# A change to a kernel

A Trainium2 kernel in raw Bass. Each change is traced through the code before it is run; then its result is given, and at the end why.

## The inputs

From the reference program:

~~~python
kernel_name = 'mk_early_fusion_embed_d1_tok_img768_r4_630dcc'
~~~

The reference program's inputs, by name, type and shape:

~~~text
x: float32 [16, 3, 128, 128]
x_txt: int32 [16, 128]
L0_tok_ln_weight: float32 [3840]
L0_tok_ln_bias: float32 [3840]
L0_tok_proj_weight: float32 [192, 3840]
L0_tok_proj_bias: float32 [192]
L0_txt_wte: float32 [50257, 192]
L0_txt_W_proj: float32 [512, 192]
L0_txt_ln_w: float32 [192]
L0_txt_ln_b: float32 [192]
L0_txt_W_val: float32 [512, 192]
L0_txt_W_out: float32 [192, 512]
L0_txt_trace0: float32 [8, 64, 64]
L0_attn_qkv_w: float32 [576, 192]
L0_attn_proj_w: float32 [192, 192]
L0_attn_proj_b: float32 [192]
L0_attn_rand_matrix: float32 [12, 16, 32]
L0_ffn_weight_t: int8 [192, 192]
L0_ffn_bias: float32 [192]
~~~

## The kernel

This version passes the check below. Parts that the changes do not touch are left out, as marked.

~~~python
from contextlib import ExitStack
import concourse.bass as bass
from concourse import mybir
ALU = mybir.AluOpType
ACT = mybir.ActivationFunctionType
AX = mybir.AxisListType
F32 = mybir.dt.float32
BF16 = mybir.dt.bfloat16
I32 = mybir.dt.int32
I8 = mybir.dt.int8
B, CH, IMG = 16, 3, 128
PATCH = 16
NW = IMG // PATCH
WIN = PATCH + 2
ROWS = CH * WIN
PIX = ROWS * WIN
PCH = -(-PIX // 128)
PK = PATCH * PATCH * 5 * CH
SEQ = 128
SPB = 8
TT = SEQ // SPB
D = 192
DA, DB = 128, D - 128
NHT, DT = 8, 64
HT = NHT * DT
NH, DH, M = 12, 16, 32
G = 3
HG = NH // G
GD, GM = HG * DH, HG * M
GO = GD + HG
NP = NW * NW
KB = PK // 8
ZB = PATCH // 2 * CH * WIN
TOK = NP + SEQ
PAIRS = B // 2
PT = 2 * TOK
EPS = 1e-5
ATT_EPS = 1e-12
ACT_SCALE = 0.02
EFF_SCALE = 0.02 * 0.01
LR, DECAY = 0.1, 0.99
MAGIC = 1.5 * 2.0 ** 23
def early_fusion_embed(nc, x, x_txt, ln_weight, ln_bias, proj_weight, proj_bias, wte, W_proj, ln_w, ln_b,
                       W_val, W_out, trace0, qkv_w, att_proj_w, att_proj_b, rand_matrix, ffn_w, ffn_b, out):
    with ExitStack() as ctx:
        def sb(name, shape, dt=F32):
            return ctx.enter_context(nc.sbuf_tensor(name, shape, dt))
        def sem(name):
            return ctx.enter_context(nc.semaphore(name))
        bank = [ctx.enter_context(nc.psum_tensor(f"bank{i}", [128, 512], F32)) for i in range(8)]
        ident = sb("ident", [128, 128])
        identb = sb("identb", [128, 128], BF16)
        ones = sb("ones", [128, 128])
        half = sb("half", [128, 16])
# ... lines 55 to 61 left out
        wvoT_a, wvoT_b = sb("wvoT_a", [DA, 2 * D]), sb("wvoT_b", [DB + 1, 2 * D])
        headmask = sb("headmask", [128, GD])
        rnd = sb("rnd", [128, G, M])
        bdq, bdk = sb("bdq", [128, G, GM]), sb("bdk", [128, G, GM])
        ffn8_a, ffn8_b = sb("ffn8_a", [DA, D // 4], I32), sb("ffn8_b", [DB, D // 4], I32)
        ffnw_a, ffnw_b = sb("ffnw_a", [DA, D], BF16), sb("ffnw_b", [DB + 1, D], BF16)
        fbias = sb("fbias", [128, D])
# ... lines 69 to 73 left out
        rows = sb("rows", [128, (TT + 2) * D + TT * (D + 1)])
        tok = rows[:, 0:(TT + 2) * D].rearrange("p (t d) -> p t d", d=D)
        xh = rows[:, (TT + 2) * D:(TT + 2) * D + TT * (D + 1)].rearrange("p (t d) -> p t d", d=D + 1)
        H = rows[:, 0:PAIRS * 3 * D].rearrange("p (t d) -> p t d", d=D)
# ... lines 78 to 94 left out
        mult = sb("mult", [128, PIX])
# ... lines 96 to 122 left out
        xn = cut(128, 3 * D).rearrange("p (t d) -> p t d", t=3)
        xT_a, xT_b = cut(DA, PT), cut(DB + 1, PT)
        Sq = cut(128, G * PT).rearrange("p (g n) -> p g n", g=G)
        Sk = cut(128, G * PT).rearrange("p (g n) -> p g n", g=G)
        qf = cut(128, G * PT).rearrange("p (g n) -> p g n", g=G)
        kf = cut(128, 3 * G * GM).rearrange("p (t n) -> p t n", t=3)
        vt = cut(128, 2 * G * (GD + 1)).rearrange("p (i g n) -> p i g n", i=2, g=G)
        vp = cut(128, 2 * G * (GD + 1)).rearrange("p (g i n) -> p g i n", g=G, i=2)
        kvm = cut(128, 2 * G * GO).rearrange("p (g i n) -> p g i n", g=G, i=2)
        rden = cut(128, 3 * NH).rearrange("p (t g h) -> p t g h", t=3, g=G)
        orow = cut(128, 3 * D).rearrange("p (t d) -> p t d", t=3)
        oT_a, oT_b = cut(DA, PT), cut(DB + 1, PT)
        xn2 = cut(128, 3 * D)
        hb = cut(128, 3 * D).rearrange("p (t d) -> p t d", t=3)
        st1, mv1 = cut(128, 18).rearrange("p (t s) -> p t s", t=3), cut(128, 6).rearrange("p (t s) -> p t s", t=3)
        st2, mv2 = cut(128, 18).rearrange("p (t s) -> p t s", t=3), cut(128, 6).rearrange("p (t s) -> p t s", t=3)
        ve1, rs1, ve2, rs2 = cut(128, 3), cut(128, 3), cut(128, 3), cut(128, 3)
        assert at[0] <= 14400 - NW * D
        q8 = sb("q8", [128, 3 * D + 1], BF16)
        qT_a, qT_b = sb("qT_a", [DA, PT], BF16), sb("qT_b", [DB + 1, PT], BF16)
# ... lines 143 to 159 left out
        ts_ready, tr_ready, xh_ready = sem("ts_ready"), sem("tr_ready"), sem("xh_ready")
        xh_set, xhT_zeroed = sem("xh_set"), sem("xhT_zeroed")
        tt_mm, tt_evac, c_mm, cs_ready = sem("tt_mm"), sem("tt_evac"), sem("c_mm"), sem("cs_ready")
        chain_mm, chain_ready = sem("chain_mm"), sem("chain_ready")
        xc_ready, xsq_ready, pv_ready, pr_ready = sem("xc_ready"), sem("xsq_ready"), sem("pv_ready"), sem("pr_ready")
        px_mm, px_evac, pm_mm, hp_ready, cbc_ready = (
            sem("px_mm"), sem("px_evac"), sem("pm_mm"), sem("hp_ready"), sem("cbc_ready"))
        cbc_mm = sem("cbc_mm")
        passed = sem("passed")
        xc_padded = sem("xc_padded")
        regrouped = [sem(f"regrouped{p}") for p in range(PAIRS)]
        tx_mm, tx_evac = sem("tx_mm"), sem("tx_evac")
        const_ready = sem("const_ready")
        ln1_stats, ln1_mv, ln1_ve, ln1_rstd, xn_ready = (
            sem("ln1_stats"), sem("ln1_mv"), sem("ln1_ve"), sem("ln1_rstd"), sem("xn_ready"))
        ln2_stats, ln2_mv, ln2_ve, ln2_rstd = sem("ln2_stats"), sem("ln2_mv"), sem("ln2_ve"), sem("ln2_rstd")
        xn2_ready, xr_ready, q8_ready, hb_ready = sem("xn2_ready"), sem("xr_ready"), sem("q8_ready"), sem("hb_ready")
        xT_mm, b6_evac, b7_evac = sem("xT_mm"), sem("b6_evac"), sem("b7_evac")
        qk_mm, k_copied, k_squared, q_split = sem("qk_mm"), sem("k_copied"), sem("k_squared"), sem("q_split")
        lg_mm, exp_done = sem("lg_mm"), sem("exp_done")
        v_mm, kv_mm, kvm_ready = sem("v_mm"), sem("kv_mm"), sem("kvm_ready")
        out_mm, rden_ready, o_ready, oT_mm = sem("out_mm"), sem("rden_ready"), sem("o_ready"), sem("oT_mm")
# ... lines 182 to 187 stand in the diff
        junk3 = junk[:].rearrange("p (r s) -> p r s", s=WIN)
        RINGS = [(0.0, 0, 0), (1.0, 1, 0), (1.0, 0, 1), (3.0, 1, 1), (4.0, 2, 1), (4.0, 1, 2), (5.0, 2, 2)]
        SHIFT = [(0, 0), (0, -1), (0, 1), (-1, 0), (1, 0)]
        def window(t4, dy, dx, rows=PATCH):
            return t4[:, :, 1 + dy:1 + dy + rows, 1 + dx:1 + dx + PATCH]
        def rows_of(col, t):
            lo = (SEQ, 0, 2 * SEQ)[t]
            return col[:, lo:lo + 128]
        def batches():
            yield "wqk", [(wqk[:, g, 0:DA], g * 128) for g in range(G)], wqkT_a[:, :]
            yield "wqk", [(wqk[:, g, DA:D], g * 128) for g in range(G)], wqkT_b[0:DB, :]
# ... lines 199 to 210 left out
        EARLY = list(batches())
# ... lines 212 to 215 left out
                  wfT[:, :, DA:D]) for k, lo in ((0, ZB), (1, 0))]
        LATE_BANK = (1, 4, 2, 3)
        TEXT_AT = {3: (0, 1), 7: tuple(range(2, PAIRS - 1))}
        def steps(eng, step):
            step(0, (True, False, False))
# ... lines 221 to 248 stand in the diff
            def load(dst, src, name):
                sp.dma_start(dst, src).then_inc(ld[name], 16)
            def row(t):
                return t.rearrange("(a k) -> a k", a=1)
            def load_pw(k):
                sl = slice(k * PK // 4, (k + 1) * PK // 4)
                sp.dma_start(pw_a[:, sl], proj_weight[0:DA, sl]).then_inc(ldpwa[k], 16)
            load(idx[:, 0:TT], x_txt.rearrange("b (s t) -> (b s) t", t=TT), "idx")
            load(norm[:, 0, :], ln_weight.rearrange("(p k) -> p k", p=128), "norm")
            sp.wait_ge(idx_zeroed, 1)
# ... lines 259 to 281 left out
            sp.wait_ge(xp_zeroed, 4)
# ... lines 283 to 290 left out
            for k in range(2):
                load(rnd[k * GD:(k + 1) * GD, :, :], rand_matrix.rearrange("(g h) d m -> (h d) g m", h=HG), "rand")
            load(ffn8_a[:, :], ffn_w[0:DA, :], "ffnw")
            load(ffn8_b[:, :], ffn_w[DA:D, :], "ffnw")
            load(fbias[:, :], row(ffn_b).broadcast_to([128, D]), "fbias")
            load(wvoT_b[DB:DB + 1, D:2 * D], row(att_proj_b), "aob")
            for b in range(B):
                if b == 0:
                    sp.wait_ge(hp_ready, NW)
                lo = (b % 2) * NP
                sp.dma_start(H[lo:lo + NP, 3 * (b // 2), :],
                             HP[b::B, :, :]).then_inc(regrouped[b // 2], 16)
# ... lines 303 to 320 stand in the diff
            for k in range(2):
                act.dma_start(wqk[k * GD:(k + 1) * GD, :, :],
                              qkv_w[k * D:(k + 1) * D, :].rearrange("(g p) d -> p g d", p=GD)).then_inc(ld["wqk"], 16)
            norm_rows(act, 1)
            for n, (what, src, dst) in enumerate(EARLY):
                act.wait_ge(wt_mm, n + 1)
                parts, cols = dst.shape
                if what == "tr0":
                    nc.scalar.mul(dst, bank[n % 2][0:parts, 0:cols], DECAY).then_inc(wt_evac, 1)
                else:
                    nc.scalar.copy(dst, bank[n % 2][0:parts, 0:cols]).then_inc(wt_evac, 1)
# ... lines 332 to 380 left out
            def step(s, on):
                def key_features(*tiles):
                    for t in tiles:
                        act.wait_ge(lg_mm, 6 * s - 6 + t + 1)
                        nc.scalar.activation(kf[:, t, :], bank[2 + t % 2][:, 0:G * GM], ACT.Exp).then_inc(exp_done, 1)
                def query_features(*groups):
                    for g in groups:
                        act.wait_ge(lg_mm, 6 * s - 6 + 3 + g + 1)
                        nc.scalar.activation(qf[:, g, :], bank[2 + (3 + g) % 2][:, 0:PT],
                                             ACT.Exp).then_inc(exp_done, 1)
# ... lines 391 to 409 left out
                if on[0]:
                    for g in range(G + 1):
                        if g < G:
# ... lines 413 to 415 left out
                            nc.scalar.copy(Sq[0:GD, g, :], z[0:GD, 0:PT]).then_inc(q_split, 1)
                        if g > 0:
                            act.wait_ge(k_copied, 3 * s + g)
                            nc.scalar.activation(Sk[0:GD, g - 1, :], Sk[GD:128, g - 1, :],
                                                 ACT.Square).then_inc(k_squared, 1)
                    act.wait_ge(v_mm, s + 1)
                    for i in range(2):
                        nc.scalar.copy(vp[i * NP:(i + 1) * NP, :, i, 0:GD],
                                       bank[0][i * NP:(i + 1) * NP, 0:D].rearrange("p (g n) -> p g n", g=G))
                    nc.scalar.copy(vt[:, 0, :, 0:GD], bank[0][:, D:2 * D].rearrange("p (g n) -> p g n", g=G))
                    nc.scalar.copy(vt[:, 1, :, 0:GD],
                                   bank[1][:, 0:D].rearrange("p (g n) -> p g n", g=G)).then_inc(rows_freed, 1)
# ... lines 428 to 439 stand in the diff
            def link(ins):
                chain[0] += 1
                ins.then_inc(pool_done, 1)
                pool.wait_ge(pool_done, chain[0])
            nc.gpsimd.memset(idx[:, TT:TT + 2], 0).then_inc(idx_zeroed, 1)
# ... lines 445 to 460 left out
            nc.gpsimd.memset(half[:, :], -0.5).then_inc(half_ready, 1)
# ... lines 462 to 466 left out
            for g in range(TT // 4):
                pool.wait_ge(ts_ready, 4 * g + 4)
                sl = slice(4 * g, 4 * g + 4)
# ... lines 470 to 487 left out
            for w in range(NW):
                pool.wait_ge(pv_ready, w + 1)
                link(nc.gpsimd.tensor_scalar(pve[:, w:w + 1], pvar[:, w:w + 1], EPS, None, ALU.add))
                nc.gpsimd.tensor_tensor(prs[:, w:w + 1], pve[:, w:w + 1], half[:, 0:1], ALU.pow).then_inc(pr_ready, 1)
            pool.wait_ge(ld["fbias"], 16)
            fb3 = fbias[:, :].rearrange("p (a d) -> p a d", a=1).broadcast_to([128, 3, D])
            def step(s, on):
                if on[0]:
                    wait_apart(pool, ln1_mv, s + 1)
                    nc.gpsimd.tensor_scalar(ve1, mv1[:, :, 1], EPS, None, ALU.add).then_inc(ln1_ve, 1)
                    pool.wait_ge(ln1_ve, s + 1)
                    nc.gpsimd.tensor_tensor(rs1, ve1, half[:, 0:3], ALU.pow).then_inc(ln1_rstd, 1)
                if on[2]:
                    wait_apart(pool, ln2_mv, s - 1)
                    nc.gpsimd.tensor_scalar(ve2, mv2[:, :, 1], EPS, None, ALU.add).then_inc(ln2_ve, 1)
                    pool.wait_ge(ln2_ve, s - 1)
# ... lines 504 to 509 stand in the diff
            def link(ins):
                chain[0] += 1
                ins.then_inc(dve_done, 1)
                dve.wait_ge(dve_done, chain[0])
# ... lines 514 to 679 left out
            nc.vector.tensor_tensor(wfT[:, :, DA:D], wfT[:, :, DA:D],
                                    bank[LATE_BANK[3]][:, :].rearrange("p (j d) -> p j d", d=DB),
                                    ALU.add).then_inc(wfT_ready, 1)
# ... lines 683 to 693 left out
                    attention_constants()
            patch_out(NW - 1)
            nc.vector.memset(vt[:, :, :, GD:GD + 1], 1.0)
            link(nc.vector.memset(vp[:, :, :, :], 0.0))
            for i in range(2):
# ... lines 699 to 704 stand in the diff
                        dve.wait_ge(regrouped[s], 32)
                    wait_apart(dve, tx_evac, s + 1)
                    Hs = H[:, bass.ds(3 * s, 3), :]
                    for t in range(3):
                        nc.vector.bn_stats(st1[:, t, :], Hs[:, t, :]).then_inc(ln1_stats, 1)
                    wait_apart(dve, ln1_stats, 3 * s + 3)
                    for t in range(3):
                        ins = nc.vector.bn_aggr(mv1[:, t, :], st1[:, t, :])
                    ins.then_inc(ln1_mv, 1)
                if on[0]:
                    dve.wait_ge(ln1_rstd, s + 1)
                    for t in range(3):
                        ins = nc.vector.tensor_scalar(xn[:, t, :], Hs[:, t, :], mv1[:, t, 0:1], rs1[:, t:t + 1],
                                                      ALU.subtract, ALU.mult)
                    ins.then_inc(xn_ready, 1)
                if on[2]:
# ... lines 721 to 737 stand in the diff
                    wait_apart(dve, rows_freed, freed(s, on, "proj"))
                    for t in range(3):
                        nc.vector.bn_stats(st2[:, t, :], Hp[:, t, :]).then_inc(ln2_stats, 1)
                if on[2]:
                    wait_apart(dve, ln2_stats, 3 * s - 3)
                    for t in range(3):
                        ins = nc.vector.bn_aggr(mv2[:, t, :], st2[:, t, :])
                    ins.then_inc(ln2_mv, 1)
                if on[0]:
                    for g in range(G):
                        dve.wait_ge(qk_mm, 3 * s + g + 1)
                        z = bank[4 + g % 2]
                        nc.vector.tensor_copy(Sk[GD:128, g, :], z[GD:128, 0:PT]).then_inc(k_copied, 1)
                def quantise():
                    dve.wait_ge(ln2_rstd, s - 1)
                    for t in range(3):
                        ins = nc.vector.tensor_scalar(xn2[:, t * D:(t + 1) * D], Hp[:, t, :], mv2[:, t, 0:1],
                                                      rs2[:, t:t + 1], ALU.subtract, ALU.mult)
                    ins.then_inc(xn2_ready, 1)
                    dve.wait_ge(xn2_ready, s - 1)
                    nc.vector.tensor_scalar(xn2, xn2, 1.0 / ACT_SCALE, MAGIC, ALU.mult, ALU.add).then_inc(xr_ready, 1)
                    dve.wait_ge(xr_ready, 2 * s - 3)
# ... lines 760 to 788 stand in the diff
                    for i in range(2):
                        own = slice(i * NP, (i + 1) * NP)
                        ins = nc.vector.reciprocal(rden[own, 0], patches[own, :, i, GD:GO])
                    ins.then_inc(rden_ready, 1)
                    dve.wait_ge(rden_ready, 2 * s - 1)
                    for t in (1, 2):
                        over_sum(orow[:, t, :], 128, rden[:, t], texts[:, t - 1])
                    dve.wait_ge(rden_ready, 2 * s)
                    for i in range(2):
# ... lines 798 to 813 stand in the diff
                                                   scalar=EFF_SCALE, in1=hb[:, 0:2, :], op0=ALU.mult, op1=ALU.add)
                    nc.vector.scalar_tensor_tensor(out=Hp[:, 2, :], in0=bank[1][:, 0:D], scalar=EFF_SCALE,
                                                   in1=hb[:, 2, :], op0=ALU.mult, op1=ALU.add).then_inc(rows_freed, 1)
                if on == (True, True, False):
# ... lines 818 to 823 stand in the diff
                n = src.shape[0]
                return nc.tensor.transpose(dst, src, idt[lo:lo + n, lo:lo + n])
            def spread(n):
                if n >= 3:
                    pe.wait_ge(bc_read, n - 2 if n < 6 else n)
# ... lines 829 to 835 left out
            def early(n):
                what, src, dst = EARLY[n]
# ... lines 838 to 906 left out
            def accumulate(dst, pairs):
                for n, (a, b) in enumerate(pairs):
                    ins = nc.tensor.matmul(dst, a, b, start=(n == 0), stop=(n == len(pairs) - 1))
                return ins
# ... lines 911 to 915 left out
            def chain_b():
# ... lines 917 to 919 left out
                for j in range(4):
                    sl = slice(j * 128, (j + 1) * 128)
# ... lines 922 to 972 left out
            pe.wait_ge(hp_ready, NW)
            pe.wait_ge(px_evac, 2 * NW)
            def turn_rows(what, dst_sem):
                for k, (lo, hi) in enumerate(((0, DA), (DA, D))):
# ... lines 977 to 982 stand in the diff
                def key_logits(*tiles):
# ... lines 984 to 997 stand in the diff
                    key_logits(0, 1)
                if on[2]:
                    pe.wait_ge(o_ready, s - 1)
                    pe.wait_ge(kvm_ready, s - 1)
                    pe.wait_ge(b7_evac, freed(s, on, "proj") - 1)
                    turn_rows(orow, oT_mm)
                if on[1]:
                    key_logits(2)
                    query_logits(0)
                if on[2]:
                    pe.wait_ge(b6_evac, freed6(s, on, "proj"))
# ... lines 1009 to 1018 stand in the diff
                        pe.wait_ge(b6_evac, freed6(s, on, "v") - 1)
                        pe.wait_ge(b7_evac, freed(s, on, "v") - 1)
                    turn_rows(xn, xT_mm)
                    if first:
                        text_rows(PAIRS - 1)
                if on[1]:
                    query_logits(1, 2)
                if on[0]:
                    pe.wait_ge(b6_evac, freed6(s, on, "v"))
                    pe.wait_ge(b7_evac, freed(s, on, "v"))
                    for g in range(G):
                        if g == 2:
                            pe.wait_ge(k_copied, 3 * s + 1)
                            pe.wait_ge(q_split, 3 * s + 1)
                        sl = slice(g * 128, (g + 1) * 128)
                        accumulate(bank[4 + g % 2][:, 0:PT],
                                   [(wqkT_a[:, sl], xT_a), (wqkT_b[:, sl], xT_b)]).then_inc(qk_mm, 1)
                if on[1]:
# ... lines 1037 to 1050 stand in the diff
                    else:
                        pe.wait_ge(rows_freed, freed(s, on, "v") - 1)
                    for t in range(3):
# ... lines 1054 to 1107 stand in the diff
_OUT = ((B, TOK, D), "float32")
def kernel(**inputs):
    import numpy as _np
    import concourse.bacc as _bacc
    from concourse import mybir as _mybir
# ... lines 1113 to 1126 left out
~~~

## The check

Each version is built for the chip and then run in the instruction-level simulator with its race detector on. The run must end, and the outputs must be finite and agree with the reference within bounds. A version can fail by a data race, a semaphore race, a deadlock, NaN or inf, wrong values, a read of memory that it has not written, or a refusal by the build. The simulator fills memory that was never written with NaN and refuses most reads of bytes that still belong to an earlier tile. The race detector takes semaphore waits and drains, with what follows from them, as order. Queue order serves between TensorE's matmuls and transposes, except in the row-tile case below; on another engine it does not order a compute instruction's write after an earlier compute instruction's read, whatever the distance. It also counts as data races, when nothing orders them, two engines on one PSUM bank and 32-partition quadrant, reads included; two matmuls from different row tiles of one tiling mode into one bank and quadrant; and two Pool instructions in which different Q7 cores both read or both write the same 16 partitions, the cores being counted from each operand's start partition. A wait on an engine's compute instruction covers its earlier compute instructions. Most reads of SBUF or PSUM bytes last written under another tensor's name are refused, padding included.

## Change 1, to the kernel above

~~~diff
--- before.py
+++ after.py
@@ -182,6 +182,9 @@
         proj_mm, rows_freed, ct_mm, ffn_mm, stored = (
             sem("proj_mm"), sem("rows_freed"), sem("ct_mm"), sem("ffn_mm"), sem("stored"))
         tile_summed, tile_final = sem("tile_summed"), sem("tile_final")
+        qT_ready, tail_xn2, tail_xr, tail_q8, tail_hb = (
+            sem("qT_ready"), sem("tail_xn2"), sem("tail_xr"), sem("tail_q8"), sem("tail_hb"))
+        tail_qa, tail_qb, tail_padded = sem("tail_qa"), sem("tail_qb"), sem("tail_padded")
         xp4 = xp[:].rearrange("p (r c) s -> p c r s", c=CH)
         mult4 = mult[:].rearrange("p (r c s) -> p c r s", c=CH, r=WIN)
         mult3 = mult[:].rearrange("p (r s) -> p r s", s=WIN)
@@ -221,28 +224,30 @@
             step(1, (True, True, False))
             with eng.Fori(2, PAIRS, 1) as s:
                 step(s, (True, True, True))
-            step(PAIRS, (False, True, True))
-            step(PAIRS + 1, (False, False, True))
+        LAST, AHEAD = PAIRS - 1, PAIRS - 2
+        tail_bank = [bank[0], bank[1], bank[2]]
+        tail_q = Sq[:, 0, 0:3 * (D + 2) // 2].bitcast(BF16).rearrange("p (t d) -> p t d", t=3)
+        b3, b5, b6, b7 = (bank[i][:, :].bitcast(BF16) for i in (3, 5, 6, 7))
+        turned = [(b7, b7[:, PT:2 * PT]), (b6, b6[:, PT:2 * PT]), (b3, b5)]
+        tail_rows = [bank[4][:, 0:D], bank[4][:, D:2 * D], bank[5][:, 0:D]]
         def wait_apart(eng, semaphore, count):
             eng.wait_ge(semaphore, count)
             eng.sem_inc(passed, 1)
         def freed(s, on, what):
             if not on[2]:
                 return s + 1
-            before = 3 * s - 4 if on[1] else 3 * s - 5
-            order = ["proj", "v", "ffn"] if on[0] else ["proj", "ffn"]
-            return before + order.index(what) + 1
+            return 3 * s - 4 + ["proj", "v", "ffn"].index(what) + 1
         def freed6(s, on, what):
             if not on[2]:
                 return s + 1
-            return (2 * s - 2 if on[1] else 2 * s - 3) + ("proj", "v").index(what) + 1
+            return 2 * s - 2 + ("proj", "v").index(what) + 1
         def rows_bank(n):
             return 2 + 2 * (n % 3) if n < 6 else 6
         def norm_rows(eng, q):
             eng.wait_ge(norm3_ready, q + 1)
             eng.dma_start(nrow[q:6:3, :], norm3[:, q, :, :].rearrange("p v k -> p (v k)")).then_inc(ld["nrow"], 16)
-        def tile_rows(on, t):
-            return bank[t // 2][:, (t % 2) * D:(t % 2 + 1) * D] if on[1] else bank[t][:, 0:D]
+        def tile_rows(t):
+            return bank[t // 2][:, (t % 2) * D:(t % 2 + 1) * D]
         block = ctx.enter_context(nc.Block())
         @block.sync
         def _(sp):
@@ -303,18 +308,21 @@
             def step(s, on):
                 if on[2]:
                     p = s - 2
-                    if on[1]:
-                        sp.wait_ge(rows_freed, freed(s, on, "ffn"))
-                    else:
-                        sp.wait_ge(tile_final, 1)
+                    sp.wait_ge(rows_freed, freed(s, on, "ffn"))
                     sp.dma_start(out[bass.ds(2 * p, 2), 0:NP, :],
                                  H[:, bass.ds(3 * p, 1), :].rearrange("p t d -> p (t d)")).then_inc(stored, 16)
-                    if not on[1]:
-                        sp.wait_ge(tile_final, 3)
                     sp.dma_start(out[bass.ds(2 * p, 2), NP:TOK, :].rearrange("b n d -> n b d"),
                                  H[:, bass.ds(3 * p + 1, 2), :]).then_inc(stored, 16)
             steps(sp, step)
-            sp.wait_ge(stored, 32 * PAIRS)
+            sp.wait_ge(tile_final, 2)
+            sp.dma_start(out[2 * AHEAD:2 * AHEAD + 2, 0:NP, :], H[:, 3 * AHEAD, :]).then_inc(stored, 16)
+            sp.dma_start(out[2 * AHEAD:2 * AHEAD + 2, NP:TOK, :].rearrange("b n d -> n b d"),
+                         H[:, 3 * AHEAD + 1:3 * AHEAD + 3, :]).then_inc(stored, 16)
+            sp.wait_ge(tile_final, 3)
+            sp.dma_start(out[2 * LAST:2 * LAST + 2, 0:NP, :], H[:, 3 * LAST, :]).then_inc(stored, 16)
+            sp.wait_ge(tile_final, 5)
+            sp.dma_start(out[2 * LAST + 1, NP:TOK, :], H[:, 3 * LAST + 2, :]).then_inc(stored, 16)
+            sp.wait_ge(stored, 32 * PAIRS + 16)
         @block.scalar
         def _(act):
             act.dma_start(norm[:, 1, :], ln_bias.rearrange("(p k) -> p k", p=128)).then_inc(ld["norm"], 16)
@@ -428,12 +436,39 @@
                 if on[2]:
                     act.wait_ge(ct_mm, s - 2 + 1)
                     b7 = bank[7][:, :].bitcast(BF16)
-                    if on[1]:
-                        nc.scalar.copy(qT_a[:, :], b7[:, 0:PT])
-                        nc.scalar.copy(qT_b[0:DB, :], b7[0:DB, PT:2 * PT]).then_inc(b7_evac, 1)
-                    else:
-                        nc.scalar.copy(qT_a[:, :], b7[:, 0:PT]).then_inc(b7_evac, 1)
+                    nc.scalar.copy(qT_a[:, :], b7[:, 0:PT])
+                    nc.scalar.copy(qT_b[0:DB, :], b7[0:DB, PT:2 * PT]).then_inc(b7_evac, 1)
             steps(act, step)
+            def attended(p):
+                act.wait_ge(oT_mm, 2 * p + 1)
+                nc.scalar.copy(oT_a, bank[6][:, 0:PT]).then_inc(b6_evac, 1)
+                act.wait_ge(oT_mm, 2 * p + 2)
+                nc.scalar.copy(oT_b[0:DB, :], bank[7][0:DB, 0:PT]).then_inc(b7_evac, 1)
+            def key_features(t):
+                act.wait_ge(lg_mm, 6 * LAST + t + 1)
+                nc.scalar.activation(kf[:, t, :], bank[2 + t % 2][:, 0:G * GM], ACT.Exp).then_inc(exp_done, 1)
+            def query_features(g):
+                act.wait_ge(lg_mm, 6 * LAST + 3 + g + 1)
+                nc.scalar.activation(qf[:, g, :], bank[2 + (3 + g) % 2][:, 0:PT], ACT.Exp).then_inc(exp_done, 1)
+            key_features(0)
+            key_features(1)
+            attended(AHEAD)
+            key_features(2)
+            for g in range(G):
+                query_features(g)
+            attended(LAST)
+            act.wait_ge(ct_mm, AHEAD + 1)
+            nc.scalar.copy(qT_a[:, :], b3[:, 0:PT])
+            nc.scalar.copy(qT_b[0:DB, :], b3[0:DB, PT:2 * PT]).then_inc(qT_ready, 1)
+            for t in range(3):
+                sl = slice(t * 128, (t + 1) * 128)
+                act.wait_ge(ct_mm, LAST + 1 + t)
+                ins = nc.scalar.copy(qT_a[:, sl], turned[t][0][:, sl])
+                if t < 2:
+                    ins = nc.scalar.copy(qT_b[0:DB, sl], turned[t][1][0:DB, sl])
+                ins.then_inc(tail_qa, 1)
+            act.wait_ge(tile_final, 4)
+            act.dma_start(out[2 * LAST, NP:TOK, :], H[:, 3 * LAST + 1, :]).then_inc(stored, 16)
         @block.gpsimd
         def _(pool):
             chain = [0]
@@ -504,6 +539,18 @@
                     nc.gpsimd.tensor_tensor(rs2, ve2, half[:, 0:3], ALU.pow).then_inc(ln2_rstd, 1)
                     nc.gpsimd.tensor_tensor(hb, H[:, bass.ds(3 * (s - 2), 3), :], fb3, ALU.add).then_inc(hb_ready, 1)
             steps(pool, step)
+            def scale_rows(p):
+                pool.wait_ge(ln2_mv, p + 1)
+                nc.gpsimd.tensor_scalar(ve2, mv2[:, :, 1], EPS, None, ALU.add).then_inc(ln2_ve, 1)
+                pool.wait_ge(ln2_ve, p + 1)
+                nc.gpsimd.tensor_tensor(rs2, ve2, half[:, 0:3], ALU.pow).then_inc(ln2_rstd, 1)
+            scale_rows(AHEAD)
+            pool.wait_ge(xn2_ready, AHEAD + 1)
+            nc.gpsimd.tensor_tensor(hb, H[:, 3 * AHEAD:3 * AHEAD + 3, :], fb3, ALU.add).then_inc(hb_ready, 1)
+            for t in range(3):
+                pool.wait_ge(tile_summed, t + 1)
+                nc.gpsimd.tensor_tensor(xn[:, t, :], H[:, 3 * LAST + t, :], fbias[:, :], ALU.add).then_inc(tail_hb, 1)
+            scale_rows(LAST)
         @block.vector
         def _(dve):
             chain = [0]
@@ -699,6 +746,22 @@
                 nc.vector.memset(vp[i * NP:(i + 1) * NP, :, i, GD:GD + 1], 1.0)
             nc.vector.memset(xT_b[DB:DB + 1, :], 1.0)
             nc.vector.memset(oT_b[DB:DB + 1, :], 1.0).then_inc(const_ready, 1)
+            def mask_products(s):
+                dve.wait_ge(kv_mm, s)
+                kv = bank[6][:, 0:2 * G * (GD + 1)].rearrange("p (a n) -> p a n", a=2 * G)
+                km = kvm.rearrange("p g i n -> p (g i) n")
+                nc.vector.tensor_tensor(km[:, :, 0:GD], kv[:, :, 0:GD],
+                                        headmask[:, :].unsqueeze(1).broadcast_to([128, 2 * G, GD]), ALU.mult)
+                nc.vector.tensor_tensor(km[:, :, GD:GO], kv[:, :, GD:GD + 1].broadcast_to([128, 2 * G, HG]),
+                                        headmask[:, ::DH].unsqueeze(1).broadcast_to([128, 2 * G, HG]),
+                                        ALU.mult).then_inc(kvm_ready, 1)
+            def over_sum(dst, parts, sums, rows):
+                return nc.vector.scalar_tensor_tensor(
+                    out=dst.rearrange("p (g h d) -> p g h d", g=G, h=HG),
+                    in0=sums.unsqueeze(3).broadcast_to([parts, G, HG, DH]), scalar=1.0 / (ATT_EPS * M),
+                    in1=rows[:, :, 0:GD].rearrange("p g (h d) -> p g h d", h=HG), op0=ALU.min, op1=ALU.mult)
+            texts = bank[5][:, 0:2 * G * GO].rearrange("p (t g n) -> p t g n", t=2, g=G)
+            patches = bank[4][:, 0:2 * G * GO].rearrange("p (g i n) -> p g i n", g=G, i=2)
             def step(s, on):
                 if on[0]:
                     if not on[2]:
@@ -721,17 +784,7 @@
                     p = s - 2
                     Hp = H[:, bass.ds(3 * p, 3), :]
                     rows01 = bank[0][:, 0:2 * D].rearrange("p (t d) -> p t d", t=2)
-                if on[2] and not on[1]:
-                    for t in range(3):
-                        dve.wait_ge(proj_mm, s - 1 + t)
-                        ins = nc.vector.tensor_tensor(Hp[:, t, :], bank[t][:, 0:D], Hp[:, t, :], ALU.add)
-                        ins.then_inc(tile_summed, 1)
-                        if t > 0:
-                            dve.wait_ge(tile_summed, t)
-                            nc.vector.bn_stats(st2[:, t - 1, :], Hp[:, t - 1, :]).then_inc(ln2_stats, 1)
-                    dve.wait_ge(tile_summed, 3)
-                    nc.vector.bn_stats(st2[:, 2, :], Hp[:, 2, :]).then_inc(ln2_stats, 1)
-                elif on[2]:
+                if on[2]:
                     dve.wait_ge(proj_mm, s - 1)
                     nc.vector.tensor_tensor(Hp[:, 0:2, :], rows01, Hp[:, 0:2, :], ALU.add)
                     nc.vector.tensor_tensor(Hp[:, 2, :], bank[1][:, 0:D], Hp[:, 2, :], ALU.add).then_inc(rows_freed, 1)
@@ -760,29 +813,10 @@
                     nc.vector.tensor_scalar(xn2, xn2, MAGIC + 127.0, MAGIC - 128.0, ALU.min, ALU.max).then_inc(xr_ready, 1)
                     dve.wait_ge(xr_ready, 2 * s - 2)
                     nc.vector.tensor_scalar(q8[:, 0:3 * D], xn2, MAGIC, None, ALU.subtract).then_inc(q8_ready, 1)
-                def mask_products():
-                    dve.wait_ge(kv_mm, s)
-                    kv = bank[6][:, 0:2 * G * (GD + 1)].rearrange("p (a n) -> p a n", a=2 * G)
-                    km = kvm.rearrange("p g i n -> p (g i) n")
-                    nc.vector.tensor_tensor(km[:, :, 0:GD], kv[:, :, 0:GD],
-                                            headmask[:, :].unsqueeze(1).broadcast_to([128, 2 * G, GD]), ALU.mult)
-                    nc.vector.tensor_tensor(km[:, :, GD:GO], kv[:, :, GD:GD + 1].broadcast_to([128, 2 * G, HG]),
-                                            headmask[:, ::DH].unsqueeze(1).broadcast_to([128, 2 * G, HG]),
-                                            ALU.mult).then_inc(kvm_ready, 1)
-                if on[2] and on[0]:
+                if on[2]:
                     quantise()
                 if on[1]:
-                    mask_products()
-                if on[2] and not on[0]:
-                    quantise()
-                if on[1]:
-                    def over_sum(dst, parts, sums, rows):
-                        return nc.vector.scalar_tensor_tensor(
-                            out=dst.rearrange("p (g h d) -> p g h d", g=G, h=HG),
-                            in0=sums.unsqueeze(3).broadcast_to([parts, G, HG, DH]), scalar=1.0 / (ATT_EPS * M),
-                            in1=rows[:, :, 0:GD].rearrange("p g (h d) -> p g h d", h=HG), op0=ALU.min, op1=ALU.mult)
-                    texts = bank[5][:, 0:2 * G * GO].rearrange("p (t g n) -> p t g n", t=2, g=G)
-                    patches = bank[4][:, 0:2 * G * GO].rearrange("p (g i n) -> p g i n", g=G, i=2)
+                    mask_products(s)
                     dve.wait_ge(out_mm, 2 * s - 1)
                     nc.vector.reciprocal(rden[:, 1:3], texts[:, :, :, GD:GO]).then_inc(rden_ready, 1)
                     dve.wait_ge(out_mm, 2 * s)
@@ -798,16 +832,7 @@
                         own = slice(i * NP, (i + 1) * NP)
                         ins = over_sum(orow[own, 0, :], NP, rden[own, 0], patches[own, :, i])
                     ins.then_inc(o_ready, 1)
-                if on[2] and not on[1]:
-                    dve.wait_ge(ct_mm, s - 1)
-                    nc.vector.tensor_copy(qT_b[0:DB, :], bank[6][0:DB, :].bitcast(BF16)[:, 0:PT]).then_inc(b7_evac, 1)
-                    dve.wait_ge(hb_ready, s - 1)
-                    for t in range(3):
-                        dve.wait_ge(ffn_mm, s - 1 + t)
-                        nc.vector.scalar_tensor_tensor(
-                            out=Hp[:, t, :], in0=bank[t][:, 0:D], scalar=EFF_SCALE,
-                            in1=hb[:, t, :], op0=ALU.mult, op1=ALU.add).then_inc(tile_final, 1)
-                elif on[2]:
+                if on[2]:
                     dve.wait_ge(ffn_mm, s - 1)
                     dve.wait_ge(hb_ready, s - 1)
                     nc.vector.scalar_tensor_tensor(out=Hp[:, 0:2, :], in0=rows01,
@@ -818,6 +843,87 @@
                     for p in range(2, PAIRS):
                         dve.wait_ge(regrouped[p], 32)
             steps(dve, step)
+            HA, HL = H[:, 3 * AHEAD:3 * AHEAD + 3, :], H[:, 3 * LAST:3 * LAST + 3, :]
+            dve.wait_ge(proj_mm, AHEAD + 1)
+            nc.vector.tensor_tensor(HA[:, 0:2, :], bank[0][:, 0:2 * D].rearrange("p (t d) -> p t d", t=2),
+                                    HA[:, 0:2, :], ALU.add)
+            nc.vector.tensor_tensor(HA[:, 2, :], bank[1][:, 0:D], HA[:, 2, :], ALU.add).then_inc(rows_freed, 1)
+            dve.wait_ge(rows_freed, 3 * AHEAD + 3)
+            for t in range(3):
+                nc.vector.bn_stats(st2[:, t, :], HA[:, t, :]).then_inc(ln2_stats, 1)
+            dve.wait_ge(ln2_stats, 3 * AHEAD + 3)
+            for t in range(3):
+                ins = nc.vector.bn_aggr(mv2[:, t, :], st2[:, t, :])
+            ins.then_inc(ln2_mv, 1)
+            mask_products(PAIRS)
+            dve.wait_ge(ln2_rstd, AHEAD + 1)
+            for t in range(3):
+                ins = nc.vector.tensor_scalar(xn2[:, t * D:(t + 1) * D], HA[:, t, :], mv2[:, t, 0:1],
+                                              rs2[:, t:t + 1], ALU.subtract, ALU.mult)
+            ins.then_inc(xn2_ready, 1)
+            dve.wait_ge(out_mm, 2 * PAIRS - 1)
+            nc.vector.reciprocal(rden[:, 1:3], texts[:, :, :, GD:GO]).then_inc(rden_ready, 1)
+            nc.vector.memset(tail_q[:, :, D:D + 1], 0.0).then_inc(tail_padded, 1)
+            dve.wait_ge(rden_ready, 2 * PAIRS - 1)
+            for t in (1, 2):
+                over_sum(orow[:, t, :], 128, rden[:, t], texts[:, t - 1])
+            dve.wait_ge(out_mm, 2 * PAIRS)
+            for i in range(2):
+                own = slice(i * NP, (i + 1) * NP)
+                ins = nc.vector.reciprocal(rden[own, 0], patches[own, :, i, GD:GO])
+            ins.then_inc(rden_ready, 1)
+            dve.wait_ge(rden_ready, 2 * PAIRS)
+            for i in range(2):
+                own = slice(i * NP, (i + 1) * NP)
+                ins = over_sum(orow[own, 0, :], NP, rden[own, 0], patches[own, :, i])
+            ins.then_inc(o_ready, 1)
+            dve.wait_ge(xn2_ready, AHEAD + 1)
+            nc.vector.tensor_scalar(xn2, xn2, 1.0 / ACT_SCALE, MAGIC, ALU.mult, ALU.add).then_inc(xr_ready, 1)
+            dve.wait_ge(xr_ready, 2 * AHEAD + 1)
+            nc.vector.tensor_scalar(xn2, xn2, MAGIC + 127.0, MAGIC - 128.0, ALU.min, ALU.max).then_inc(xr_ready, 1)
+            dve.wait_ge(xr_ready, 2 * AHEAD + 2)
+            nc.vector.tensor_scalar(q8[:, 0:3 * D], xn2, MAGIC, None, ALU.subtract).then_inc(q8_ready, 1)
+            for t in range(3):
+                dve.wait_ge(proj_mm, LAST + 1 + t)
+                nc.vector.tensor_tensor(HL[:, t, :], tail_bank[t][:, 0:D], HL[:, t, :], ALU.add).then_inc(tile_summed, 1)
+                if t > 0:
+                    dve.wait_ge(tile_summed, t)
+                    nc.vector.bn_stats(st2[:, t - 1, :], HL[:, t - 1, :]).then_inc(ln2_stats, 1)
+            dve.wait_ge(tile_summed, 3)
+            nc.vector.bn_stats(st2[:, 2, :], HL[:, 2, :]).then_inc(ln2_stats, 1)
+            dve.wait_ge(ln2_stats, 3 * LAST + 3)
+            for t in range(3):
+                ins = nc.vector.bn_aggr(mv2[:, t, :], st2[:, t, :])
+            ins.then_inc(ln2_mv, 1)
+            dve.wait_ge(ffn_mm, AHEAD + 1)
+            dve.wait_ge(hb_ready, AHEAD + 1)
+            nc.vector.scalar_tensor_tensor(out=HA[:, 0:2, :], in0=bank[4][:, 0:2 * D].rearrange("p (t d) -> p t d", t=2),
+                                           scalar=EFF_SCALE, in1=hb[:, 0:2, :], op0=ALU.mult,
+                                           op1=ALU.add).then_inc(tile_final, 1)
+            nc.vector.scalar_tensor_tensor(out=HA[:, 2, :], in0=bank[5][:, 0:D], scalar=EFF_SCALE, in1=hb[:, 2, :],
+                                           op0=ALU.mult, op1=ALU.add).then_inc(tile_final, 1)
+            dve.wait_ge(ln2_rstd, LAST + 1)
+            dve.wait_ge(q8_ready, AHEAD + 1)
+            for t in range(3):
+                sl = slice(t * D, (t + 1) * D)
+                nc.vector.tensor_scalar(xn2[:, sl], HL[:, t, :], mv2[:, t, 0:1], rs2[:, t:t + 1],
+                                        ALU.subtract, ALU.mult).then_inc(tail_xn2, 1)
+                dve.wait_ge(tail_xn2, t + 1)
+                nc.vector.tensor_scalar(xn2[:, sl], xn2[:, sl], 1.0 / ACT_SCALE, MAGIC,
+                                        ALU.mult, ALU.add).then_inc(tail_xr, 1)
+                dve.wait_ge(tail_xr, 2 * t + 1)
+                nc.vector.tensor_scalar(xn2[:, sl], xn2[:, sl], MAGIC + 127.0, MAGIC - 128.0,
+                                        ALU.min, ALU.max).then_inc(tail_xr, 1)
+                dve.wait_ge(tail_xr, 2 * t + 2)
+                nc.vector.tensor_scalar(tail_q[:, t, 0:D], xn2[:, sl], MAGIC, None, ALU.subtract).then_inc(tail_q8, 1)
+            dve.wait_ge(ct_mm, PAIRS + 2)
+            nc.vector.tensor_copy(qT_b[0:DB, 2 * 128:PT], turned[2][1][0:DB, 2 * 128:PT]).then_inc(tail_qb, 1)
+            for t in range(3):
+                dve.wait_ge(tail_hb, t + 1)
+                dve.wait_ge(ffn_mm, LAST + 1 + t)
+                nc.vector.scalar_tensor_tensor(
+                    out=HL[:, t, :], in0=tail_bank[t][:, 0:D], scalar=EFF_SCALE,
+                    in1=xn[:, t, :], op0=ALU.mult, op1=ALU.add).then_inc(tile_final, 1)
         @block.tensor
         def _(pe):
             def turn(dst, src, lo=0, idt=ident):
@@ -977,6 +1083,40 @@
                     for t in range(3):
                         ins = turn(rows_of(bank[6 + k][0:hi - lo, :], t), what[:, t, lo:hi])
                     ins.then_inc(dst_sem, 1)
+            def key_tile(t):
+                for g in range(G):
+                    ins = accumulate(bank[2 + t % 2][:, g * GM:(g + 1) * GM], [(rows_of(Sk[:, g, :], t), bdk[:, g, :])])
+                ins.then_inc(lg_mm, 1)
+            def query_group(g):
+                accumulate(bank[2 + (3 + g) % 2][:, 0:PT], [(bdq[:, g, :], Sq[:, g, :])]).then_inc(lg_mm, 1)
+            def weigh_values():
+                for g in range(G):
+                    f, c = slice(g * GM, (g + 1) * GM), 2 * g * (GD + 1)
+                    nc.tensor.matmul(bank[6][:, c:c + 2 * (GD + 1)], kf[:, 0, f],
+                                     vp[:, g].rearrange("p i n -> p (i n)"), start=True, stop=False)
+                    for i in range(2):
+                        ins = nc.tensor.matmul(bank[6][:, c + i * (GD + 1):c + (i + 1) * (GD + 1)],
+                                               kf[:, 1 + i, f], vt[:, i, g, :], start=False, stop=(i == 1))
+                ins.then_inc(kv_mm, 1)
+            def attend_texts():
+                for t in (1, 2):
+                    for g in range(G):
+                        ins = accumulate(bank[5][:, ((t - 1) * G + g) * GO:((t - 1) * G + g + 1) * GO],
+                                         [(rows_of(qf[:, g, :], t), kvm[:, g, t - 1, :])])
+                ins.then_inc(out_mm, 1)
+            def attend_patches():
+                for g in range(G):
+                    ins = accumulate(bank[4][:, 2 * g * GO:2 * (g + 1) * GO],
+                                     [(rows_of(qf[:, g, :], 0), kvm[:, g].rearrange("p i n -> p (i n)"))])
+                ins.then_inc(out_mm, 1)
+            def proj_tile(t, to):
+                return accumulate(to, [(rows_of(oT_a, t), wvoT_a[:, D:2 * D]), (rows_of(oT_b, t), wvoT_b[:, D:2 * D])])
+            def quantised_tile(t, row, dims_a, dims_b):
+                turn(dims_a[:, t * 128:(t + 1) * 128], row[:, 0:DA], idt=identb)
+                return turn(dims_b[0:DB + 1, t * 128:(t + 1) * 128], row[:, DA:D + 1], idt=identb)
+            def ffn_tile(t, to):
+                sl = slice(t * 128, (t + 1) * 128)
+                return accumulate(to, [(qT_a[:, sl], ffnw_a[:, :]), (qT_b[:, sl], ffnw_b[:, :])])
             def step(s, on):
                 first = on == (True, False, False)
                 second = on == (True, True, False)
@@ -984,14 +1124,11 @@
                     for t in tiles:
                         if not (second and t < 2):
                             pe.wait_ge(exp_done, 6 * s - 6 + t - 1)
-                        for g in range(G):
-                            ins = accumulate(bank[2 + t % 2][:, g * GM:(g + 1) * GM],
-                                             [(rows_of(Sk[:, g, :], t), bdk[:, g, :])])
-                        ins.then_inc(lg_mm, 1)
+                        key_tile(t)
                 def query_logits(*groups):
                     for g in groups:
                         pe.wait_ge(exp_done, 6 * s - 6 + 3 + g - 1)
-                        accumulate(bank[2 + (3 + g) % 2][:, 0:PT], [(bdq[:, g, :], Sq[:, g, :])]).then_inc(lg_mm, 1)
+                        query_group(g)
                 if on[1]:
                     pe.wait_ge(k_squared, 3 * s)
                     pe.wait_ge(q_split, 3 * s)
@@ -1009,10 +1146,8 @@
                     pe.wait_ge(b7_evac, freed(s, on, "proj"))
                     pe.wait_ge(rows_freed, freed(s, on, "proj") - 1)
                     for t in range(3):
-                        ins = accumulate(tile_rows(on, t),
-                                         [(rows_of(oT_a, t), wvoT_a[:, D:2 * D]), (rows_of(oT_b, t), wvoT_b[:, D:2 * D])])
-                        if t == 2 or not on[1]:
-                            ins.then_inc(proj_mm, 1)
+                        ins = proj_tile(t, tile_rows(t))
+                    ins.then_inc(proj_mm, 1)
                 if on[0]:
                     pe.wait_ge(xn_ready, s + 1)
                     if not first:
@@ -1037,14 +1172,7 @@
                     if second:
                         pe.wait_ge(rows_freed, 1)
                     pe.wait_ge(exp_done, 6 * s - 6 + 3)
-                    for g in range(G):
-                        f, c = slice(g * GM, (g + 1) * GM), 2 * g * (GD + 1)
-                        nc.tensor.matmul(bank[6][:, c:c + 2 * (GD + 1)], kf[:, 0, f],
-                                         vp[:, g].rearrange("p i n -> p (i n)"), start=True, stop=False)
-                        for i in range(2):
-                            ins = nc.tensor.matmul(bank[6][:, c + i * (GD + 1):c + (i + 1) * (GD + 1)],
-                                                   kf[:, 1 + i, f], vt[:, i, g, :], start=False, stop=(i == 1))
-                    ins.then_inc(kv_mm, 1)
+                    weigh_values()
                 if on[0]:
                     if first:
                         pe.wait_ge(tx_evac, PAIRS)
@@ -1054,54 +1182,84 @@
                         ins = accumulate(bank[t // 2][:, (t % 2) * D:(t % 2 + 1) * D],
                                          [(rows_of(xT_a, t), wvoT_a[:, 0:D]), (rows_of(xT_b, t), wvoT_b[:, 0:D])])
                     ins.then_inc(v_mm, 1)
-                def quantised_rows():
+                if on[2]:
                     pe.wait_ge(q8_ready, s - 1)
                     pe.wait_ge(b7_evac, freed(s, on, "ffn") - 1)
-                    if not on[1]:
-                        pe.wait_ge(b6_evac, freed6(s, on, "proj"))
                     b7 = bank[7][:, :].bitcast(BF16)
-                    dims_b = b7[0:DB + 1, PT:2 * PT] if on[1] else bank[6][0:DB + 1, :].bitcast(BF16)[:, 0:PT]
                     for t in range(3):
-                        turn(b7[:, t * 128:(t + 1) * 128], q8[:, t * D:t * D + DA], idt=identb)
-                        ins = turn(dims_b[:, t * 128:(t + 1) * 128], q8[:, t * D + DA:(t + 1) * D + 1], idt=identb)
+                        ins = quantised_tile(t, q8[:, t * D:(t + 1) * D + 1], b7, b7[:, PT:2 * PT])
                     ins.then_inc(ct_mm, 1)
-                def attend():
+                if on[1]:
                     pe.wait_ge(kvm_ready, s)
                     pe.wait_ge(exp_done, 6 * s)
                     if on[0]:
                         pe.wait_ge(k_copied, 3 * s + 2)
                         pe.wait_ge(q_split, 3 * s + 2)
-                    for t in (1, 2):
-                        for g in range(G):
-                            ins = accumulate(bank[5][:, ((t - 1) * G + g) * GO:((t - 1) * G + g + 1) * GO],
-                                             [(rows_of(qf[:, g, :], t), kvm[:, g, t - 1, :])])
-                    ins.then_inc(out_mm, 1)
+                    attend_texts()
                     if on[0]:
                         pe.wait_ge(k_copied, 3 * s + 3)
                         pe.wait_ge(q_split, 3 * s + 3)
-                    for g in range(G):
-                        ins = accumulate(bank[4][:, 2 * g * GO:2 * (g + 1) * GO],
-                                         [(rows_of(qf[:, g, :], 0), kvm[:, g].rearrange("p i n -> p (i n)"))])
-                    ins.then_inc(out_mm, 1)
-                if on[2] and on[0]:
-                    quantised_rows()
-                if on[1]:
-                    attend()
-                if on[2] and not on[0]:
-                    quantised_rows()
+                    attend_patches()
                 if on[2]:
-                    pe.wait_ge(b7_evac, freed(s, on, "ffn") + (not on[1]))
-                    if on[1]:
-                        pe.wait_ge(rows_freed, freed(s, on, "ffn") - 1)
-                    else:
-                        pe.wait_ge(tile_summed, 3)
+                    pe.wait_ge(b7_evac, freed(s, on, "ffn"))
+                    pe.wait_ge(rows_freed, freed(s, on, "ffn") - 1)
                     for t in range(3):
-                        sl = slice(t * 128, (t + 1) * 128)
-                        ins = accumulate(tile_rows(on, t),
-                                         [(qT_a[:, sl], ffnw_a[:, :]), (qT_b[:, sl], ffnw_b[:, :])])
-                        if t == 2 or not on[1]:
-                            ins.then_inc(ffn_mm, 1)
+                        ins = ffn_tile(t, tile_rows(t))
+                    ins.then_inc(ffn_mm, 1)
             steps(pe, step)
+            pe.wait_ge(k_squared, 3 * PAIRS)
+            pe.wait_ge(q_split, 3 * PAIRS)
+            for t in range(2):
+                pe.wait_ge(exp_done, 6 * LAST + t - 1)
+                key_tile(t)
+            pe.wait_ge(o_ready, AHEAD + 1)
+            pe.wait_ge(kvm_ready, AHEAD + 1)
+            pe.wait_ge(b7_evac, PAIRS + 2 * AHEAD)
+            turn_rows(orow, oT_mm)
+            pe.wait_ge(exp_done, 6 * LAST + 1)
+            key_tile(2)
+            pe.wait_ge(exp_done, 6 * LAST + 2)
+            query_group(0)
+            pe.wait_ge(b6_evac, PAIRS + AHEAD + 1)
+            pe.wait_ge(b7_evac, PAIRS + 2 * AHEAD + 1)
+            pe.wait_ge(rows_freed, PAIRS + 2 * AHEAD)
+            for t in range(3):
+                ins = proj_tile(t, tile_rows(t))
+            ins.then_inc(proj_mm, 1)
+            for g in (1, 2):
+                pe.wait_ge(exp_done, 6 * LAST + 3 + g - 1)
+                query_group(g)
+            pe.wait_ge(exp_done, 6 * LAST + 3)
+            weigh_values()
+            pe.wait_ge(kvm_ready, PAIRS)
+            pe.wait_ge(exp_done, 6 * PAIRS)
+            attend_texts()
+            attend_patches()
+            pe.wait_ge(o_ready, PAIRS)
+            turn_rows(orow, oT_mm)
+            pe.wait_ge(q8_ready, AHEAD + 1)
+            for t in range(3):
+                ins = quantised_tile(t, q8[:, t * D:(t + 1) * D + 1], b3, b3[:, PT:2 * PT])
+            ins.then_inc(ct_mm, 1)
+            pe.wait_ge(b6_evac, PAIRS + LAST + 1)
+            pe.wait_ge(b7_evac, PAIRS + 2 * AHEAD + 2)
+            pe.wait_ge(rows_freed, PAIRS + 2 * AHEAD + 1)
+            for t in range(3):
+                proj_tile(t, tail_bank[t][:, 0:D]).then_inc(proj_mm, 1)
+            pe.wait_ge(qT_ready, 1)
+            for t in range(3):
+                ins = ffn_tile(t, tail_rows[t])
+            ins.then_inc(ffn_mm, 1)
+            pe.wait_ge(tail_padded, 1)
+            for t in range(3):
+                pe.wait_ge(tail_q8, t + 1)
+                quantised_tile(t, tail_q[:, t, 0:D + 1], *turned[t]).then_inc(ct_mm, 1)
+            pe.wait_ge(tile_summed, 3)
+            for t in range(3):
+                pe.wait_ge(tail_qa, t + 1)
+                if t == 2:
+                    pe.wait_ge(tail_qb, 1)
+                ffn_tile(t, tail_bank[t][:, 0:D]).then_inc(ffn_mm, 1)
 _INS = ["x", "x_txt", "L0_tok_ln_weight", "L0_tok_ln_bias", "L0_tok_proj_weight", "L0_tok_proj_bias", "L0_txt_wte",
         "L0_txt_W_proj", "L0_txt_ln_w", "L0_txt_ln_b", "L0_txt_W_val", "L0_txt_W_out", "L0_txt_trace0",
         "L0_attn_qkv_w", "L0_attn_proj_w", "L0_attn_proj_b", "L0_attn_rand_matrix", "L0_ffn_weight_t", "L0_ffn_bias"]
~~~

### Trace

1. Hunks in order.
 - Eight `tail_*`/`qT_ready` semaphores are added.
 - `steps` ends after the Fori. `LAST`=7, `AHEAD`=6, `tail_bank` (banks 0, 1, 2), `tail_q` (over Sq group 0), `turned` (banks 7, 6, 3 and 5) and `tail_rows` (banks 4, 5) are new. `freed` and `freed6` lose their `not on[1]` forms.
 - SP: output DMAs for pairs 6 and 7 move to a tail.
 - ACT: a tail with exps, evacuations and one DMA.
 - Pool: `scale_rows`, with `hb` for pair 6 and `xn` as the bias row for pair 7.
 - DVE: helpers hoisted, drain branches removed, long tail.
 - PE: helpers hoisted, tail interleaving pairs 6 and 7.

2. Counts after the loop (steps 0 and 1, then 2..7). `rows_freed`: 1+1+6·3 = 20. `b7_evac`: 20. `b6_evac`: 2+12 = 14. `exp_done` and `lg_mm`: 42. `proj_mm`, `ct_mm`, `ffn_mm`, `q8_ready`, `ln2_mv`: 6. `xr_ready`: 12. `kvm_ready`, `o_ready`: 7. `out_mm`: 14. PE waits `PAIRS + 2 * AHEAD` = 20 and `PAIRS + AHEAD + 1` = 15, both matching. A full step takes `freed` as 3s-4 plus position, the old loop formula.

3. Do the logit banks rotate safely? Exps 41 and 42 read banks 2 and 3. Key tile 0 (bank 2) waits 41, tile 1 (bank 3) 42, tile 2 43, query 0 44, query 1 45, query 2 46. Each is the last reader of its bank. ACT does key 0, key 1, `attended(AHEAD)`, key 2, then queries; PE turns orow between key 1 and key 2, so neither waits on something behind itself.

4. Banks 6 and 7. Turning pair 6 waits `kvm_ready` 7 (DVE has read kv from bank 6) and `b7_evac` 20. `weigh_values` overwrites bank 6 after `b6_evac` 15. Turning pair 7 comes after `kvm_ready` 8 and `b7_evac` 21. `turned[0]` and `turned[1]` write after `b7_evac` 22 and `b6_evac` 16. `attended(LAST)` gives exactly those. Every reader precedes the next writer.

5. Banks 0 to 2. Pair 6's projection waits `rows_freed` 20. DVE sums it and makes 21; its own wait is `3 * AHEAD + 3` = 21. Pair 7's projection waits 21, and bank 2's exp reader is covered by `exp_done` 48. DVE reads bank t while PE fills t+1, a different bank. Pair 7's FFN waits `tile_summed` 3, after all three reads.

6. Banks 3, 4 and 5. Pair 6's quantised rows go to bank 3 after exp 48. Its 768 bf16 columns take 1536 of 2048 bytes. ACT copies them and increments `qT_ready`, which PE awaits before FFN 6 into banks 4 and 5. The previous readers there are DVE's `texts` and `patches`, closed by `o_ready` 8. Does the third turned tile overwrite bank 5 while DVE still reads `bank[5][:, 0:D]`? It waits `tail_q8` 3, which DVE raises after both `tile_final` instructions, so the read is complete. ACT reads bank 3 and DVE bank 5 only after `ct_mm` 10.

7. `ct_mm` tail: 7 for pair 6, then 8, 9, 10. ACT waits `LAST + 1 + t` = 8, 9, 10, and DVE `PAIRS + 2` = 10. ACT's qT overwrite is after 8, and PE issued FFN 6 ahead of that transpose; a wait on the transpose covers the earlier matmuls. The Trainium skill's tensor page says matmuls start and complete in program order. Tile 2's qT_b comes from DVE and PE waits `tail_qb`. Row DB of qT_b stays the preset row.

8. `tail_q`: 3·194/2 = 291 floats of Sq's 384 in group 0, giving 582 bf16. The memset of column D follows `out_mm` 15, which follows PE's read of Sq group 0. Columns 0..191 are written per tile, column 192 by the memset, and the transpose reads 0:193, so no unwritten byte is used. Row starts at 388-byte steps are 4-byte aligned. Transposes take bf16 to bf16 views with `identb`.

9. DVE self-ordering, where queue order is not enough.
 - xn2 for pair 6 overwrites what step 7's q8 subtract read: DVE waited `ffn_mm` 6 there, which follows PE's `q8_ready` 6.
 - rden and orow rewrites follow `out_mm` 15, after PE turned orow on `o_ready` 7.
 - st2 and mv2 for pair 7 follow `ln2_rstd` 7 and `xn2_ready` 7.
 - xn2 for pair 7 follows `q8_ready` 7.
 - The in-place chain waits `tail_xn2` t+1, `tail_xr` 2t+1 and 2t+2.
 - kvm is rewritten after `out_mm` 14, awaited in step 7.

10. Pool. ve2 is rewritten after `ln2_mv` 7 or 8, each raised by DVE after it waited for the previous `ln2_rstd`. rs2's readers precede the same increment. hb waits `xn2_ready` 7, past DVE's read of hb in step 7. xn is last read by PE's `turn_rows(xn)` in step 7, before `proj_mm` 8, so `tile_summed` covers it. DVE writes final H only after `hb_ready` 7 or `tail_hb` t+1. All operands start at partition 0, so the Q7 cores keep to their own partitions.

11. Is there a cycle? DVE reaches `o_ready` 8 through `proj_mm` 7, `kv_mm` 8, `out_mm` 15 and 16, none of which needs pair 6's q8. DVE then writes q8; PE turns pair 7, then q8. `proj_mm` 8 needs `attended(LAST)`; `ffn_mm` 7 needs ACT's qT copy; `ln2_rstd` 8 needs Pool after `tile_summed` 3; then `tail_q8`, `ct_mm` 8..10, `tail_qa`, `tail_qb`, `ffn_mm` 8..10. The chain always advances.

12. Outputs. `tile_final`: pair 6 at 1 and 2, pair 7 at 3, 4, 5. SP waits 2, 3, 5; ACT waits 4 for tile 1. `stored`: 6·32 + 32 + 48 = 272 = 32·8 + 16. Batch 2·LAST takes H tile 1 and batch 2·LAST+1 tile 2, as the old rearrangement did.

13. The old tail used `wait_apart` where plain `wait_ge` now stands. It adds an increment of `passed`; the printed lines give it no consumer, and the thresholds are the same, so no data order hangs on it. Lines 391 to 409 of ACT are left out and not judged.

14. No fault was found. The riskiest new access is the transpose into bank 5 over pair 6's FFN rows, closed by `pe.wait_ge(tail_q8, t + 1)` behind DVE's `tile_final` reads. The forecast is a pass, with residual risk in the many hand counts.

Verdict before the run: it passes the check (chance of passing: 86 in 100).

### Result

The version passed the check. It also gave the right result on a Trainium2 chip.

## Why change 1 passed

A near version failed with a data race:

~~~text
RaceCondition: Single-core race (core 0)
WRITE(q8) without proper synchronization with prior op READ(q8) which is PE instruction #906, but this WRITE is only synchronized with PE instructions through #904.
Prior Instruction I-2181 :  PE Matmult out=[dt.bfloat16@bank6_set:[[1024, 65], [1, 128]]] in=[dt.bfloat16@identb_set:[[128, 128], [1, 128]], dt.bfloat16@q8_set+128:[[577, 128], [1, 65]]] start_tensor_calc=True stop_tensor_calc=True is_transpose=True tile_size=(128, 128) tile_position=(0, 0)  update:S[ct_mm]++1
[cut]
~~~

From that version to this one (the hunks that bear on the fault; 3 others are left out):

~~~diff
--- before.py
+++ after.py
@@ -185,5 +185,5 @@
         qT_ready, tail_xn2, tail_xr, tail_q8, tail_hb = (
             sem("qT_ready"), sem("tail_xn2"), sem("tail_xr"), sem("tail_q8"), sem("tail_hb"))
-        tail_qa, tail_qb = sem("tail_qa"), sem("tail_qb")
+        tail_qa, tail_qb, tail_padded = sem("tail_qa"), sem("tail_qb"), sem("tail_padded")
         xp4 = xp[:].rearrange("p (r c) s -> p c r s", c=CH)
         mult4 = mult[:].rearrange("p (r c s) -> p c r s", c=CH, r=WIN)
@@ -227,4 +227,7 @@
         LAST, AHEAD = PAIRS - 1, PAIRS - 2
         tail_bank = [bank[0], bank[1], bank[2]]
+        tail_q = Sq[:, 0, 0:3 * (D + 2) // 2].bitcast(BF16).rearrange("p (t d) -> p t d", t=3)
+        b3, b5, b6, b7 = (bank[i][:, :].bitcast(BF16) for i in (3, 5, 6, 7))
+        turned = [(b7, b7[:, PT:2 * PT]), (b6, b6[:, PT:2 * PT]), (b3, b5)]
         tail_rows = [bank[4][:, 0:D], bank[4][:, D:2 * D], bank[5][:, 0:D]]
         def wait_apart(eng, semaphore, count):
@@ -859,4 +864,5 @@
             dve.wait_ge(out_mm, 2 * PAIRS - 1)
             nc.vector.reciprocal(rden[:, 1:3], texts[:, :, :, GD:GO]).then_inc(rden_ready, 1)
+            nc.vector.memset(tail_q[:, :, D:D + 1], 0.0).then_inc(tail_padded, 1)
             dve.wait_ge(rden_ready, 2 * PAIRS - 1)
             for t in (1, 2):
@@ -910,11 +916,7 @@
                                         ALU.min, ALU.max).then_inc(tail_xr, 1)
                 dve.wait_ge(tail_xr, 2 * t + 2)
-                if t == 0:
-                    dve.wait_ge(ct_mm, AHEAD + 1)
-                nc.vector.tensor_scalar(q8[:, sl], xn2[:, sl], MAGIC, None, ALU.subtract).then_inc(tail_q8, 1)
-            for t in range(3):
-                dve.wait_ge(ct_mm, LAST + 1 + t)
-                nc.vector.tensor_copy(qT_b[0:DB, t * 128:(t + 1) * 128],
-                                      bank[6][0:DB, :].bitcast(BF16)[:, t * 128:(t + 1) * 128]).then_inc(tail_qb, 1)
+                nc.vector.tensor_scalar(tail_q[:, t, 0:D], xn2[:, sl], MAGIC, None, ALU.subtract).then_inc(tail_q8, 1)
+            dve.wait_ge(ct_mm, PAIRS + 2)
+            nc.vector.tensor_copy(qT_b[0:DB, 2 * 128:PT], turned[2][1][0:DB, 2 * 128:PT]).then_inc(tail_qb, 1)
             for t in range(3):
                 dve.wait_ge(tail_hb, t + 1)
@@ -1110,7 +1112,7 @@
             def proj_tile(t, to):
                 return accumulate(to, [(rows_of(oT_a, t), wvoT_a[:, D:2 * D]), (rows_of(oT_b, t), wvoT_b[:, D:2 * D])])
-            def quantised_tile(t, dims_a, dims_b):
-                turn(dims_a[:, t * 128:(t + 1) * 128], q8[:, t * D:t * D + DA], idt=identb)
-                return turn(dims_b[0:DB + 1, t * 128:(t + 1) * 128], q8[:, t * D + DA:(t + 1) * D + 1], idt=identb)
+            def quantised_tile(t, row, dims_a, dims_b):
+                turn(dims_a[:, t * 128:(t + 1) * 128], row[:, 0:DA], idt=identb)
+                return turn(dims_b[0:DB + 1, t * 128:(t + 1) * 128], row[:, DA:D + 1], idt=identb)
             def ffn_tile(t, to):
                 sl = slice(t * 128, (t + 1) * 128)
@@ -1250,11 +1251,13 @@
                 ins = ffn_tile(t, tail_rows[t])
             ins.then_inc(ffn_mm, 1)
+            pe.wait_ge(tail_padded, 1)
             for t in range(3):
                 pe.wait_ge(tail_q8, t + 1)
-                quantised_tile(t, bank[7][:, :].bitcast(BF16), bank[6][:, :].bitcast(BF16)).then_inc(ct_mm, 1)
+                quantised_tile(t, tail_q[:, t, 0:D + 1], *turned[t]).then_inc(ct_mm, 1)
             pe.wait_ge(tile_summed, 3)
             for t in range(3):
                 pe.wait_ge(tail_qa, t + 1)
-                pe.wait_ge(tail_qb, t + 1)
+                if t == 2:
+                    pe.wait_ge(tail_qb, 1)
                 ffn_tile(t, tail_bank[t][:, 0:D]).then_inc(ffn_mm, 1)
 _INS = ["x", "x_txt", "L0_tok_ln_weight", "L0_tok_ln_bias", "L0_tok_proj_weight", "L0_tok_proj_bias", "L0_txt_wte",
~~~

The tightest place is the padding column. The second transpose of each quantised tile reads one column past its 192 values, through `row[:, DA:D + 1]`. In `q8`, tiles stand 192 columns apart, so for tiles 0 and 1 that extra column is the first column of the next tile.

The near version quantised pair 7 tile by tile into `q8`. DVE waited only for `ct_mm` at `AHEAD + 1`, and only when `t == 0`. The message's read, `q8_set+128` with `[1, 65]`, covers columns 128 to 192, which is tile 0's second transpose. The racing write is tile 1's, to columns 192 to 383: PE waits for tile 0's write before this read, and tile 2's starts at column 384. The overlap is column 192, and no wait orders that write after instruction #906.

Here `tail_q` has rows of `D + 2` = 194. Tile 0's two transposes read bf16 columns 0 to 192, while tile 1 starts at 194. Each row has its own padding, zeroed by `memset(tail_q[:, :, D:D + 1], 0.0)`, and PE waits `tail_padded` before reading. `tail_q` lies over Sq group 0, free once `out_mm` reaches 15.

Loop and pair 6 fill all three `q8` tiles with one instruction before PE reads, so no tile write lands between transposes. The deciding rule comes from the message and the stated check: a write after another engine's read needs a wait.

The trace in hindsight. The forecast was right. Step 8 decided it: 291 of 384 floats, 582 bf16 elements, rows 388 bytes apart, a zeroed column 192 and a read of 0:193. It did not ask whether one tile's padded read meets the next tile's write, nor name PE's `tail_padded` wait, so the spacing of 194 was checked for size and alignment only. Step 2's `exp_done`, `b6_evac` and `b7_evac` counts rest partly on left-out ACT lines; step 13 leaves lines 391 to 409 unjudged. The pass settles those counts and the absence of a cycle for the simulator; the correct chip result is a separate run.

To carry over. When a batch that one instruction wrote is split into per-tile writes consumed by another engine, compare each tile's full read extent, padding column included, with the next tile's write, and check that a wait or separate bytes keep them apart.
